# A change to a kernel

A Trainium2 kernel in Tile for eight cores. Each change is traced through the code before it is run; then its result is given, and at the end why.

## The inputs

From the reference program:

~~~python
kernel_name = 'mk_cond_seq_d2_seqx_r4_2e5cb8'
~~~

The reference program's inputs, by name, type and shape, before any split over the cores:

~~~text
x: bfloat16 [2, 1024, 256]
cond_2048: bfloat16 [2, 512]
mask_BxS_ff1: bfloat16 [2, 1024]
mask_BxSx1_fk1: bfloat16 [2, 1024, 1]
L0_cond_norm_w: bfloat16 [256]
L0_cond_norm_b: bfloat16 [256]
L0_cond_q_w: bfloat16 [256, 256]
L0_cond_q_b: bfloat16 [256]
L0_cond_k_w: bfloat16 [256, 256]
L0_cond_k_b: bfloat16 [256]
L0_cond_v_w: bfloat16 [256, 256]
L0_cond_v_b: bfloat16 [256]
L0_cond_emb_w: bfloat16 [512, 512]
L0_cond_emb_b: bfloat16 [512]
L0_cond_sb_norm_w: bfloat16 [256]
L0_cond_sb_norm_b: bfloat16 [256]
L0_cond_out_w: bfloat16 [256, 256]
L0_cond_out_b: bfloat16 [256]
L1_cond_ln_w: bfloat16 [256]
L1_cond_ln_b: bfloat16 [256]
L1_cond_Wq: bfloat16 [256, 256]
L1_cond_bq: bfloat16 [256]
L1_cond_Wk: bfloat16 [256, 256]
L1_cond_bk: bfloat16 [256]
L1_cond_Wv: bfloat16 [256, 256]
L1_cond_bv: bfloat16 [256]
L1_cond_W_emb: bfloat16 [512, 512]
L1_cond_b_emb: bfloat16 [512]
L1_cond_ln2_w: bfloat16 [256]
L1_cond_ln2_b: bfloat16 [256]
L1_cond_W_out: bfloat16 [256, 256]
L1_cond_b_out: bfloat16 [256]
~~~

## The kernel

This version passes the check below. Parts that the changes do not touch are left out, as marked.

~~~python
import ml_dtypes
import numpy as np
from concourse import bass, mybir
from concourse.kernels.custom_comms.operand import DstId, remote_transfer
from concourse.libnrt import PhysicalAddress, get_dma_mask_from_physical, logical_to_physical_core_id
AF = mybir.ActivationFunctionType
OP = mybir.AluOpType
AX = mybir.AxisListType
ET = mybir.EngineType
F32 = mybir.dt.float32
I32 = mybir.dt.int32
BF = mybir.dt.bfloat16
EPS = 1e-5
SHIFT = 24.0
GROUPS = [list(range(8))]
def input_shard_spec():
    return {
        "x": ("core_a", None, None),
        "cond_2048": ("core_a", None),
        "mask_BxS_ff1": ("core_a", None),
        "mask_BxSx1_fk1": ("core_a", None, None),
    }
def chip_of(arm):
    rank = arm.logical % 8
    phys = lambda r: logical_to_physical_core_id(arm.logical - rank + r, arm.node_id_4, trn_type="TRN2")
    assert phys(rank) == int(arm) % 128 and all(phys(r) // 8 == phys(rank) // 8 for r in range(8))
    return rank, phys(rank), phys
def run(*gens):
    res = [None] * len(gens)
    live = list(range(len(gens)))
    while live:
        for i in list(live):
            try:
                next(gens[i])
            except StopIteration as e:
                res[i] = e.value
                live.remove(i)
    return res
def stagger(first, second, extra):
    order = [(0, 1), (1, 1), (0, 2), (1, 1), (0, 1), (1, 1), (0, 8), (1, 5), (0, 1), (1, 3), (0, 1), (1, 3)]
    gens = [first, second]
    for j, (i, n) in enumerate(order):
        for _ in range(n):
            next(gens[i])
        if j == 10:
            extra()
    return run(first, second)
def kernel(tc, ins, outs):
    nc = tc.nc
# ... lines 50 to 64 left out
    ):
        def bank(name, dt=F32):
            return psm.tile([128, 512] if dt == F32 else [128, 1024], dt, name=name, tag="m")
        def abank(name, dt=F32):
            return psa.tile([128, 512] if dt == F32 else [128, 1024], dt, name=name, tag="acc")
        def sbank(name, dt=F32):
            return pss.tile([128, 1024] if dt == F32 else [128, 2048], dt, name=name, tag="s")
        wq = wp.tile([128, 2, 256], BF, name="wq")
        wk = wp.tile([128, 2, 256], BF, name="wk")
        wv = wp.tile([128, 2, 256], BF, name="wv")
        ct = wp.tile([128, 134], BF, name="ct")
# ... lines 76 to 79 left out
        ident, par, ind = ct[:, 0:128], ct[:, 128:130], ct[:, 130:134]
        xq = [wp.tile([128, 2, 256], BF, name=f"xq{i}") for i in range(4)]
        def xload(i):
            nc.sync.dma_start(out=xq[i][:], in_=x[0, bass.ds(((pid_sp + i) & 3) * 256, 256), :].rearrange("(t p) d -> p t d", p=128))
        xload(0)
        rows1 = wp.tile([6, 128], BF, name="rows1")
# ... lines 86 to 88 left out
        rowsm = wp.tile([8, 128], BF, name="rowsm")
# ... lines 90 to 93 left out
        def brow(name):
            t = wp.tile([128, 256], BF, name="b_" + name)
            nc.sync.dma_start(out=t[:], in_=ins[name][:].partition_broadcast(128))
            return t
# ... lines 98 to 100 left out
        rows2 = wp.tile([26, 128], BF, name="rows2")
# ... lines 102 to 110 left out
        m1row = wp.tile([2, 128], BF, name="m1row")
        nc.sync.dma_start(out=m1row[:], in_=ins["mask_BxSx1_fk1"][0, bass.ds((pid_sp & 3) * 256, 256), 0].rearrange("(t p) -> t p", p=128))
        def wload(name, nk):
            t = wp.tile([128, nk, ins[name].shape[1]], BF, name="w_" + name)
            nc.sync.dma_start(out=t[:], in_=pcv(ins[name][:, :]))
            return t
        we0 = wload("L0_cond_emb_w", 4)
        wo0 = wload("L0_cond_out_w", 2)
        ob0 = brow("L0_cond_out_b")
        we1 = wload("L1_cond_W_emb", 4)
        wk1 = wload("L1_cond_Wk", 2)
        wv1 = wload("L1_cond_Wv", 2)
        wq1 = wload("L1_cond_Wq", 2)
        bv1 = brow("L1_cond_bv")
        wo1 = wload("L1_cond_W_out", 2)
        bo1 = brow("L1_cond_b_out")
        zt = wp.tile([128, 512], BF, name="zt")
        nc.vector.memset(zt[:], 0.0)
        act0 = wp.tile([1, 1], F32, name="act0")
        nc.vector.memset(act0[:], 0.0)
        nc.scalar.activation(act0[:], act0[:], AF.Exp)
        vt = wp.tile([128, 8, 16, 17], BF, name="vt")
        v1 = wp.tile([128, 2, 8, 33], BF, name="v1")
        nc.gpsimd.memset(v1[:, :, :, 32:33], 1.0)
        def g_rstd(src, name):
            s6 = ap.tile([128, 6], F32, name="s6_" + name, tag="s6", bufs=4)
            mv = ap.tile([128, 2], F32, name="mv_" + name, tag="mv", bufs=8)
            ve = ap.tile([128, 1], F32, name="ve_" + name, tag="ve", bufs=4)
            hv = ap.tile([128, 1], F32, name="hv_" + name, tag="hv", bufs=4)
            yi = ap.tile([128, 1], I32, name="yi_" + name, tag="yi", bufs=4)
            nc.vector.bn_stats(s6[:], src)
            yield
            nc.vector.bn_aggr(mv[:], s6[:])
            yield
            nc.vector.tensor_scalar(ve[:], mv[:, 1:2], EPS, None, OP.add)
            yield
            nc.vector.tensor_scalar(hv[:], mv[:, 1:2], EPS, -0.5, OP.add, OP.mult)
            nc.vector.tensor_scalar(yi[:], ve[:].bitcast(I32), -0.5, float(0x5F3759DF), OP.mult, OP.add)
            yield
            y = yi[:].bitcast(F32)
            for it in range(2):
                a = ap.tile([128, 1], F32, name=f"na{it}_" + name, tag="na", bufs=4)
                y2 = ap.tile([128, 1], F32, name=f"ny{it}_" + name, tag=f"ny{it}", bufs=8)
                nc.vector.scalar_tensor_tensor(a[:], y, hv[:], y, OP.mult, OP.mult)
                yield
                nc.vector.scalar_tensor_tensor(y2[:], a[:], 1.5, y, OP.add, OP.mult)
                yield
                y = y2[:]
            return mv[:, 0:1], y
        def g_norm(src, name):
            mean, rs = yield from g_rstd(src, name)
            xh = ap.tile([128, 256], BF, name="xh_" + name, tag="xh", bufs=6)
            nc.vector.tensor_scalar(xh[:], src, mean, rs, OP.subtract, OP.mult)
            yield
            return xh
        def g_bn(srcs, name):
            T = len(srcs)
            mv = wp.tile([128, T, 2], F32, name="mvb_" + name)
            s6s = []
            for t in range(T):
                s6 = ap.tile([128, 6], F32, name=f"s6b_{name}{t}", tag="s6b", bufs=4)
                nc.vector.bn_stats(s6[:], srcs[t])
                s6s.append(s6)
                yield
            for t in range(T):
                nc.vector.bn_aggr(mv[:, t, :], s6s[t][:])
                yield
            return mv
        def pool_rstd(mv, T, name):
            sm = lambda n, dt=F32: wp.tile([128, T], dt, name=f"{n}_{name}")
# ... lines 181 to 194 left out
        def warm(n, name, cols=512):
            w = sbank("warm" + name)
            for _ in range(n):
                nc.tensor.matmul(w[:, 0:cols], lhsT=zt[:, 0:128], rhs=zt[:, 0:cols], start=True, stop=True)
# ... lines 199 to 201 left out
        qp = wp.tile([128, 2, 2, 8, 128], BF, name="qp")
        nc.vector.memset(qp[:, 0], 0.0)
        nc.gpsimd.memset(qp[:, 1], 0.0)
        kT = wp.tile([128, 2, 8, 128], BF, name="kT")
        parb = par.unsqueeze(2).to_broadcast([128, 2, 128])
        warm(6, "0")
        c1 = wp.tile([128, 6], F32, name="c1")
# ... lines 209 to 211 left out
        mcol = wp.tile([128, 8], F32, name="mcol")
        kw = wp.tile([128, 8], F32, name="kw")
        vbm = wp.tile([128, 8, 256], BF, name="vbm")
        xTo = [[wp.tile([128, 128], BF, name=f"xTo{t}{c}") for c in range(2)] for t in range(2)]
        def v_evac(m, pv):
            nc.vector.scalar_tensor_tensor(vt[:, m, :, 0:16], pv.rearrange("p (h d) -> p h d", h=16), mcol[:, m:m + 1], vbm[:, m, :].rearrange("p (h d) -> p h d", h=16), OP.mult, OP.add)
        def own_tp(t, xh, alloc, act):
            tp = [alloc(f"tpo{t}{c}", BF) for c in range(2)]
            for c in range(2):
                nc.tensor.transpose(tp[c][:, 0:128], xh[:, c * 128:c * 128 + 128], ident)
            if act:
                nc.scalar.activation(xTo[t][0][:], tp[0][:, 0:128], AF.Identity, bias=nb(0), scale=nw(0))
            else:
                nc.vector.tensor_scalar(xTo[t][0][:], tp[0][:, 0:128], nw(0), nb(0), OP.mult, OP.add)
            nc.scalar.activation(xTo[t][1][:], tp[1][:, 0:128], AF.Identity, bias=nb(1), scale=nw(1))
        def own_mm(t, c, w, p):
            for k in range(2):
                nc.tensor.matmul(p[:, 0:128], lhsT=w[:, k, c * 128:c * 128 + 128], rhs=xTo[t][k][:], start=k == 0, stop=k == 1)
        def own_qmm(t, c, alloc):
            pq = alloc(f"pqo{t}{c}")
            own_mm(t, c, wq, pq)
            return pq
        def own_qev(t, c, pq, split):
            q2 = ap.tile([128, 2, 128], BF, name=f"q2{t}{c}", tag="q2")
            nc.vector.scalar_tensor_tensor(q2[:], pq[:, 0:128].unsqueeze(1).to_broadcast([128, 2, 128]), qb(c), parb, OP.add, OP.mult)
            for i in range(4):
                o, s_ = qp[32 * i:32 * i + 32, t, c, 2 * i:2 * i + 2, :], q2[32 * i:32 * i + 32]
                if split[i] == "a":
                    nc.scalar.activation(o, s_, AF.Copy)
                else:
                    nc.vector.tensor_copy(o, s_)
        def own_q(t, c, alloc, split):
            own_qev(t, c, own_qmm(t, c, alloc), split)
        def own_vmm(t):
            pv = bank(f"pvo{t}")
            for k in range(2):
                nc.tensor.matmul(pv[:, 0:256], lhsT=xTo[t][k][:], rhs=wv[:, k, :], start=k == 0, stop=k == 1)
            return pv
        def own_vev(t, pv):
            v_evac(t, pv[:, 0:256])
        def g_c1():
            for _ in range(3):
                yield
            nc.vector.tensor_copy(c1[:], pt[:, 0:6])
        def masks():
            pm = abank("pt_m", BF)
            nc.tensor.transpose(pm[:, 0:8], rowsm[:], ident[0:8, 0:8])
            nc.vector.tensor_copy(mcol[:], pm[:, 0:8])
            nc.vector.tensor_scalar(kw[:], mcol[:], -1.0, 1.0e6, OP.add, OP.mult)
            nc.scalar.activation(kw[:], kw[:], AF.Exp)
        def masks2():
            nc.vector.tensor_tensor(mcol[:], mcol[:], kw[:], OP.mult)
            nc.gpsimd.tensor_copy(vt[:, :, :, 16], kw[:].unsqueeze(2).to_broadcast([128, 8, 16]))
            for m in range(2):
                nc.gpsimd.tensor_scalar(vbm[:, m, :], vb[:], mcol[:, m:m + 1], 0.0, OP.mult, OP.add)
        seq = [(p, t) for p, t in [(0, 0), (0, 1), (1, 0), (1, 1), (2, 0), (3, 0), (2, 1), (3, 1)]]
        units = [(t, 2 * p + ml, c) for p, t in seq for ml in range(2) for c in range(2)]
        NU = len(units)
# ... lines 270 to 272 left out
        def emit_s(k):
            t, m, c = units[k]
            s = sbank(f"s{k}").rearrange("p (j a n) -> p j a n", j=2, a=4)
            stile[k] = s
            for j in range(2):
                r = slice(64 * j, 64 * j + 64)
                nc.tensor.matmul(s[:, j], lhsT=kT[r, c, m, :], rhs=qp[r, t, c, 4 * j:4 * j + 4, :], start=True, stop=True)
        def emit_exp(k):
            s = stile.pop(k)
            pe = ap.tile([128, 8, 128], BF, name=f"p{k}", tag="pe", bufs=4)
            nc.scalar.activation(pe[:].rearrange("p a n -> p (a n)"), s.rearrange("p a b n -> p (a b n)"), AF.Exp, bias=-SHIFT)
            return pe
        def emit_pv(k, pe):
            t, m, c = units[k]
            if acc[t] is None:
                acc[t] = abank(f"acc{t}")
            seen[t] += 1
            for j in range(8):
                h = 8 * c + j
                nc.tensor.matmul(acc[t][:, 17 * h:17 * h + 17], lhsT=pe[:, j, :], rhs=vt[:, m, h, :], start=seen[t] == 1 and j == 0, stop=seen[t] >= 15, skip_group_check=True)
        def xh_of(p, mv, rs, o):
            xhs = []
            for t in range(2):
                xh = ap.tile([128, 256], BF, name=f"xh_p{p}{t}", tag="xh", bufs=6)
                nc.vector.tensor_scalar(xh[:], xq[p][:, t, :], mv[:, o + t, 0:1], rs[:, o + t:o + t + 1], OP.subtract, OP.mult)
                xhs.append(xh)
            return xhs
        def vbm_of(p):
            for t in range(2):
                nc.gpsimd.tensor_scalar(vbm[:, 2 * p + t, :], vb[:], mcol[:, 2 * p + t:2 * p + t + 1], 0.0, OP.mult, OP.add)
        def g_other(p):
            gb = g_bn([xq[p][:, t, :] for t in range(2)], f"p{p}")
            next(gb)
            next(gb)
            yield
            mv = run(gb)[0]
            rs = pool_rstd(mv, 2, f"p{p}")
            vbm_of(p)
            yield
            xhs = xh_of(p, mv, rs, 0)
            yield
            yield from g_pair(p, xhs)
        def g_pair(p, xhs):
            tp = bank(f"tp{p}", BF)
            v = tp[:, 0:512].rearrange("p (c t n) -> p c t n", c=2, t=2)
            for c in range(2):
                for t in range(2):
                    nc.tensor.transpose(v[:, c, t, :], xhs[t][:, c * 128:c * 128 + 128], ident)
            xt = ap.tile([128, 2, 256], BF, name=f"xt{p}", tag="xt")
            for c in range(2):
                nc.vector.tensor_scalar(xt[:, c, :], v[:, c].rearrange("p t n -> p (t n)"), nw(c), nb(c), OP.mult, OP.add)
            yield
            for c in range(2):
                pk = bank(f"pk{p}{c}")
                for k in range(2):
                    nc.tensor.matmul(pk[:, 0:256], lhsT=wk[:, k, c * 128:c * 128 + 128], rhs=xt[:, k, :], start=k == 0, stop=k == 1)
                nc.vector.tensor_copy(kT[:, c, 2 * p:2 * p + 2, :].rearrange("p t n -> p (t n)"), pk[:, 0:256])
            yield
            for t in range(2):
                pv = bank(f"pv{p}{t}")
                for k in range(2):
                    nc.tensor.matmul(pv[:, 0:256], lhsT=xt[:, k, t * 128:t * 128 + 128], rhs=wv[:, k, :], start=k == 0, stop=k == 1)
                v_evac(2 * p + t, pv[:, 0:256])
            yield
        xh0, xh1, _ = run(g_norm(xq[0][:, 0, :], "o0"), g_norm(xq[0][:, 1, :], "o1"), g_c1())
        own_tp(0, xh0, bank, False)
        gst = g_bn([xq[1][:, t, :] for t in range(2)], "p1")
        masks()
# ... lines 341 to 343 left out
        pk = sbank("pko00")
# ... lines 345 to 348 left out
        pk = bank("pko01")
# ... lines 350 to 369 left out
        xhp1 = xh_of(1, mv1, rs1, 0)
        vbm_of(1)
        c2 = wp.tile([128, 28], F32, name="c2")
        c2c = lambda k, c: c2[:, rix[k] + c:rix[k] + c + 1]
        m1c = c2[:, 26:28]
        sc = wp.tile([128, 4], BF, name="sc")
        kmb = wp.tile([128, 2], F32, name="kmb")
        m1k = wp.tile([128, 2], F32, name="m1k")
        k1w = wp.tile([128, 2], F32, name="k1w")
        vbm1 = wp.tile([128, 2, 256], BF, name="vbm1")
        r0 = wp.tile([128, 2, 256], F32, name="r0")
        halves = [wp.tile([128, 4], F32, name=f"hf{i}") for i in range(2)]
        def g_cond():
            pt = bank("pt_r2", BF)
            nc.tensor.transpose(pt[:, 0:26], rows2[:], ident[0:26, 0:26])
            nc.tensor.transpose(pt[:, 26:28], m1row[:], ident[0:2, 0:2])
            nc.vector.tensor_copy(c2[:], pt[:, 0:28])
            yield
            ctn = wp.tile([128, 4], F32, name="ctn")
            cc0 = c2[:, rix["cond"]:rix["cond"] + 4]
            nc.scalar.activation(ctn[:], cc0, AF.Tanh, scale=0.5)
            nc.vector.scalar_tensor_tensor(ctn[:], ctn[:], 1.0, cc0, OP.add, OP.mult)
            nc.vector.tensor_scalar(sc[:], ctn[:], 0.5, None, OP.mult)
            nc.vector.tensor_scalar(kmb[:], m1c, -1.0, 1.0e6, OP.add, OP.mult)
            for t in range(2):
                nc.gpsimd.tensor_scalar(vbm1[:, t, :], bv1[:], m1c[:, t:t + 1], 0.0, OP.mult, OP.add)
                nc.gpsimd.tensor_tensor(r0[:, t, :], xq[0][:, t, :], ob0[:], OP.add)
            yield
            for li, (we, kb, kw_, kb2) in enumerate([(we0, "L0_cond_emb_b", "L0_cond_sb_norm_w", "L0_cond_sb_norm_b"), (we1, "L1_cond_b_emb", "L1_cond_ln2_w", "L1_cond_ln2_b")]):
                pe_ = bank("pe_" + kb)
                for j in range(4):
                    for k in range(4):
                        nc.tensor.matmul(pe_[:, j:j + 1], lhsT=we[:, k, j * 128:j * 128 + 128], rhs=sc[:, k:k + 1], start=k == 0, stop=k == 3)
                    if j == 1:
                        yield
                e = wp.tile([128, 4], F32, name="e_" + kb)
                f = 1.0 if li else 0.5
                nc.vector.tensor_tensor(e[:], pe_[:, 0:4], c2[:, rix[kb]:rix[kb] + 4], OP.add)
                if not li:
                    nc.vector.tensor_scalar(e[:], e[:], 0.5, None, OP.mult)
                g = wp.tile([128, 2], F32, name="g_" + kb)
                nc.vector.tensor_scalar(g[:], e[:, 0:2], f, None, OP.add)
                hf = halves[li]
                nc.vector.tensor_tensor(hf[:, 0:2], g[:], c2[:, rix[kw_]:rix[kw_] + 2], OP.mult)
                nc.vector.tensor_tensor(hf[:, 2:4], g[:], c2[:, rix[kb2]:rix[kb2] + 2], OP.mult)
                nc.vector.tensor_tensor(hf[:, 2:4], hf[:, 2:4], e[:, 2:4], OP.add)
                yield
        def g_tail(yv, rz, H, half, resid, wo, name, dt_out, hidden=False, silu=False):
            dh = 256 // H
            yn = ap.tile([128, 256], F32, name="yn_" + name, tag="yn")
            nc.vector.tensor_tensor(yn[:].rearrange("p (h d) -> p h d", h=H), yv, rz.unsqueeze(2).to_broadcast([128, H, dh]), OP.mult)
            yield
            xh = yield from g_norm(yn[:], name)
            if hidden:
                v = [bank(f"tp{c}_" + name, BF)[:, 0:128] for c in range(2)]
            else:
                v = [sbank(f"tp{c}_" + name, BF)[:, 0:128] for c in range(2)]
            hs = ap.tile([128, 2, 128], BF, name="hs_" + name, tag="hs")
            for c in range(2):
                nc.tensor.transpose(v[c], xh[:, c * 128:c * 128 + 128], ident)
            yield
            if silu:
                for c in range(2):
                    nc.scalar.activation(hs[:, c], v[c], AF.Silu, bias=half[:, 2 + c:3 + c], scale=half[:, c:c + 1])
            elif hidden:
                th = ap.tile([128, 2, 128], F32, name="th_" + name, tag="th")
                u = ap.tile([128, 2, 128], F32, name="u_" + name, tag="u")
                for c in range(2):
                    nc.vector.tensor_scalar(u[:, c], v[c], half[:, c:c + 1], half[:, 2 + c:3 + c], OP.mult, OP.add)
                nc.scalar.activation(th[:], u[:], AF.Tanh)
                nc.vector.scalar_tensor_tensor(hs[:], th[:], 1.0, u[:], OP.add, OP.mult)
            else:
                th = ap.tile([128, 2, 128], F32, name="th_" + name, tag="th")
                u = ap.tile([128, 2, 128], F32, name="u_" + name, tag="u")
                nc.vector.tensor_scalar(u[:, 1], v[1], half[:, 1:2], half[:, 3:4], OP.mult, OP.add)
                nc.scalar.activation(th[:, 0], v[0], AF.Tanh, bias=half[:, 2:3], scale=half[:, 0:1])
                nc.scalar.activation(th[:, 1], v[1], AF.Tanh, bias=half[:, 3:4], scale=half[:, 1:2])
                nc.vector.tensor_scalar(u[:, 0], v[0], half[:, 0:1], half[:, 2:3], OP.mult, OP.add)
                for c in range(2):
                    nc.vector.scalar_tensor_tensor(hs[:, c], th[:, c], 1.0, u[:, c], OP.add, OP.mult)
            yield
            po = bank("po_" + name)
            for k in range(2):
                nc.tensor.matmul(po[:, 0:256], lhsT=hs[:, k, :], rhs=wo[:, k, :], start=k == 0, stop=k == 1)
            xo = ap.tile([128, 256], dt_out, name="xo_" + name, tag="xo_" + name)
            nc.vector.tensor_tensor(xo[:], po[:, 0:256], resid, OP.add)
            yield
            return xo
        rall = wp.tile([128, 50], F32, name="rall")
        def g_tail0(t, hidden):
            a = acc[t][:, 0:272].rearrange("p (h e) -> p h e", e=17)
            rz = rall[:, 16 * t:16 * t + 16]
            nc.vector.reciprocal(rz, a[:, :, 16])
            yield
            return (yield from g_tail(a[:, :, 0:16], rz, 16, halves[0], r0[:, t, :], wo0, f"t0{t}", F32, hidden))
        eqT = wp.tile([128, 2, 2, 128], BF, name="eqT")
        ek = wp.tile([128, 2, 256], BF, name="ek")
        r1 = wp.tile([128, 2, 256], F32, name="r1")
        rzq = rall[:, 32:48].rearrange("p (t h) -> p t h", t=2)
        attp = [None]
        x1 = [None, None]
        def g_front(t):
            name = f"f{t}"
            xh = yield from g_norm(x1[t][:], name)
            tp = [sbank(f"tp{c}_" + name, BF) for c in range(2)]
            xt = [ap.tile([128, 128], BF, name=f"xt{c}_" + name, tag=f"xt1{c}") for c in range(2)]
            for c in range(2):
                nc.tensor.transpose(tp[c][:, 0:128], xh[:, c * 128:c * 128 + 128], ident)
            yield
            if t == 0:
                nc.scalar.activation(xt[0][:], tp[0][:, 0:128], AF.Identity, bias=c2c("L1_cond_ln_b", 0), scale=c2c("L1_cond_ln_w", 0))
            else:
                nc.vector.tensor_scalar(xt[0][:], tp[0][:, 0:128], c2c("L1_cond_ln_w", 0), c2c("L1_cond_ln_b", 0), OP.mult, OP.add)
            nc.scalar.activation(xt[1][:], tp[1][:, 0:128], AF.Identity, bias=c2c("L1_cond_ln_b", 1), scale=c2c("L1_cond_ln_w", 1))
            yield
            pk = bank("pk1_" + name)
            pv = bank("pv1_" + name)
            for w, p in ((wk1, pk), (wv1, pv)):
                for k in range(2):
                    nc.tensor.matmul(p[:, 0:256], lhsT=xt[k][:], rhs=w[:, k, :], start=k == 0, stop=k == 1)
            nc.scalar.activation(ek[:, t, :], pk[:, 0:256], AF.Exp, bias=kmb[:, t:t + 1])
            yield
            nc.vector.scalar_tensor_tensor(v1[:, t, :, 0:32], pv[:, 0:256].rearrange("p (h d) -> p h d", h=8), m1c[:, t:t + 1], vbm1[:, t, :].rearrange("p (h d) -> p h d", h=8), OP.mult, OP.add)
            yield
            if attp[0] is None:
                attp[0] = abank("attp")
            for h in range(8):
                c, i = h // 4, h % 4
                nc.tensor.matmul(attp[0][32 * i:32 * i + 32, c * 33:c * 33 + 33], lhsT=ek[:, t, 32 * h:32 * h + 32], rhs=v1[:, t, h, :], start=t == 0 and c == 0, stop=t == 1, skip_group_check=True)
            yield
            return xt
        def g_q1(t, xt):
            for c in range(2):
                pq = sbank(f"pq1_{t}{c}")
                for k in range(2):
                    nc.tensor.matmul(pq[:, 0:128], lhsT=wq1[:, k, c * 128:c * 128 + 128], rhs=xt[k][:], start=k == 0, stop=k == 1)
                nc.scalar.activation(eqT[:, c, t, :], pq[:, 0:128], AF.Exp, bias=c2c("L1_cond_bq", c))
            yield
            pz = bank(f"pz{t}")
            for c in range(2):
                nc.tensor.matmul(pz[:, 4 * c:4 * c + 4], lhsT=eqT[:, c, t, :], rhs=ind, start=True, stop=True)
            nc.vector.reciprocal(rzq[:, t, :], pz[:, 0:8])
            nc.gpsimd.tensor_tensor(r1[:, t, :], x1[t][:], bo1[:], OP.add)
            yield
        def g_a():
            x1[0] = yield from g_tail0(0, True)
            return (yield from g_front(0))
        plan = {}
        def put(k0, g, n):
            for i in range(n):
                plan.setdefault(k0 + i, []).append(g)
        put(3, g_pair(1, xhp1), 3)
        g2, g3, gc = g_other(2), g_other(3), g_cond()
        for k, g in ((4, g2), (4, g2), (6, g3), (6, g3), (7, gc), (9, gc), (9, g2), (10, g2), (12, g2), (13, g2), (13, g3), (14, g3), (16, g3), (17, g3), (18, gc), (19, gc), (20, gc), (21, gc)):
            put(k, g, 1)
        allg = [wp.tile([128, 8, 256], BF, name=f"allg{t}") for t in range(2)]
        def fill(n, cols=384):
            w = bank("fill")
            for _ in range(n):
                nc.tensor.matmul(w[:, 0:cols], lhsT=zt[:, 0:128], rhs=zt[:, 0:cols], start=True, stop=True)
        def step(g, n=1):
            for _ in range(n):
                next(g)
        ga = None
        for k in range(NU):
# ... lines 535 to 538 left out
            for g in plan.get(k, []):
                next(g, None)
            if k == 22:
                for t in range(2):
                    nc.gpsimd.memset(allg[t][:], 0.0)
            if k == 23:
                ga = g_a()
                step(ga, 11)
            if k == 27:
                step(ga, 1)
            if k == 29:
                step(ga, 2)
            if k == 30:
                step(ga, 6)
            if k in (6, 8, 9, 10, 15) or 18 <= k <= 28:
                fill(1)
        def g_b():
            x1[1] = yield from g_tail0(1, False)
            return (yield from g_front(1))
        gb = g_b()
        for who, n in ((gb, 1), (ga, 1), (gb, 1), (ga, 2), (gb, 1), (ga, 1), (gb, 3), (ga, 1), (gb, 2), (ga, 1), (gb, 4), (ga, 1), (gb, 1), (ga, 1)):
            step(who, n)
        xt1 = run(gb, ga)
        att = wp.tile([128, 66], F32, name="att")
        nc.vector.tensor_copy(att[:], attp[0][:, 0:66])
        every = wp.tile([128, 4, 66], F32, name="every")
        with tc.collective(replica_groups=GROUPS, shared_outs=[every[:]], sems=1, alternate_barrier_sems=True) as cc:
            for arm in tc.SwitchCoreId([ET.Pool], n=256):
# ... lines 567 to 574 left out
                cc.remote_dma_fused(transfers)
            cc.wait_inc(cc.sems[0], 16, acquire=[every[:]])
        run(g_q1(0, xt1[1]), g_q1(1, xt1[0]))
        nc.scalar.activation(act0[:], act0[:], AF.Silu)
        asum = wp.tile([128, 2, 33], F32, name="asum")
        nc.vector.tensor_reduce(asum[:].rearrange("p a b -> p (a b)"), every[:].rearrange("p s f -> p f s"), axis=AX.X, op=OP.add)
        rk = rall[:, 48:50]
        nc.vector.reciprocal(rk, asum[:, :, 32])
        abd = wp.tile([128, 2, 128], BF, name="abd")
        indb = ind.unsqueeze(2).to_broadcast([128, 4, 32])
        def make_abd(asum, rk):
            for c in range(2):
                nc.vector.scalar_tensor_tensor(abd[:, c, :].rearrange("p (i l) -> p i l", i=4), asum[:, c, 0:32].unsqueeze(1).to_broadcast([128, 4, 32]), rk[:, c:c + 1], indb, OP.mult, OP.mult)
        make_abd(asum, rk)
        fl = wp.tile([1, 1], F32, name="fl")
        fall = wp.tile([1, 8, 1], F32, name="fall")
        fint = wp.tile([1, 1], I32, name="fint")
        onec = wp.tile([128, 1], BF, name="onec")
        nc.gpsimd.memset(onec[:], 1.0)
        def flag():
            cl = wp.tile([128, 50], F32, name="cl")
            ok = wp.tile([128, 50], F32, name="ok")
            okm = wp.tile([128, 1], BF, name="okm")
            nc.vector.tensor_scalar(cl[:], rall[:], 1e-30, 1e20, OP.max, OP.min)
            nc.vector.tensor_tensor(ok[:], cl[:], rall[:], OP.is_equal)
            nc.vector.tensor_reduce(okm[:], ok[:], axis=AX.X, op=OP.min)
            pf = bank("pf")
            nc.tensor.matmul(pf[0:1, 0:1], lhsT=okm[:], rhs=onec[:], start=True, stop=True)
            nc.vector.tensor_copy(fl[:], pf[0:1, 0:1])
            with tc.collective(replica_groups=GROUPS, shared_outs=[fall[:]], sems=1) as cc:
                inc = cc.remote_dma_broadcast_einops(fall[:], fl[:], remote_sem=cc.sems[0], repeat="R p f -> S p R f")
                cc.wait_inc(cc.sems[0], inc, acquire=[fall[:]])
        of = out.rearrange("b s d -> (b s) d").rearrange("(r t p) d -> t p r d", t=2, p=128)
        def g_out(t, pre="t"):
            py = abank(f"py{pre}{t}")
            for c in range(2):
                nc.tensor.matmul(py[:, c * 128:c * 128 + 128], lhsT=eqT[:, c, t, :], rhs=abd[:, c, :], start=True, stop=True)
            yield
            xo = yield from g_tail(py[:, 0:256].rearrange("p (h d) -> p h d", h=8), rzq[:, t, :], 8, halves[1], r1[:, t, :], wo1, f"{pre}1{t}", BF, silu=True)
            return xo
        def slow():
            pv_ = nc.vector.partition_id()
            pl = pv_ & 4
            onesr = wp.tile([1, 128], BF, name="onesr")
            nc.vector.memset(onesr[:], 1.0)
            mrow = wp.tile([128, 4, 256], BF, name="s_mrow")
            for i in range(4):
                nc.sync.dma_start(out=mrow[:, i, :], in_=ins["mask_BxS_ff1"][0, bass.ds(((pid_sp + i) & 3) * 256, 256)].partition_broadcast(128))
            m1b = wp.tile([128, 256], BF, name="s_m1b")
            nc.sync.dma_start(out=m1b[:], in_=ins["mask_BxSx1_fk1"][0, bass.ds((pid_sp & 3) * 256, 256), 0].partition_broadcast(128))
            bqb = brow("L1_cond_bq")
            mb = wp.tile([128, 1024], F32, name="s_mb")
            nc.vector.tensor_scalar(mb[:], mrow[:].rearrange("p a b -> p (a b)"), -1.0, 1.0e6, OP.add, OP.mult)
            mb1 = wp.tile([128, 256], F32, name="s_mb1")
            nc.vector.tensor_scalar(mb1[:], m1b[:], -1.0, 1.0e6, OP.add, OP.mult)
            kk = wp.tile([128, 2, 256], F32, name="s_kk")
            x1s = []
            for t in range(2):
                sacc = abank(f"s_acc{t}")
                z = ap.tile([128, 16], F32, name=f"s_z{t}", tag="s_z")
                for h in range(16):
# ... lines 636 to 640 left out
                    sm = ap.tile([128, 1024], F32, name=f"s_m{t}{h}", tag="s_m")
                    nc.vector.tensor_tensor(sm[:], ps[:], mb[:], OP.add)
                    mx = ap.tile([128, 1], F32, name=f"s_x{t}{h}", tag="s_x")
                    nc.vector.tensor_reduce(mx[:], sm[:], axis=AX.X, op=OP.max)
                    nc.vector.tensor_scalar(mx[:], mx[:], -1.0, None, OP.mult)
                    pe = ap.tile([128, 1024], BF, name=f"s_p{t}{h}", tag="s_p")
# ... lines 647 to 650 left out
                    pT = ap.tile([128, 8, 128], BF, name=f"s_pT{t}{h}", tag="s_pT")
# ... lines 652 to 654 left out
                rz = ap.tile([128, 16], F32, name=f"s_rz{t}", tag="s_rz")
                nc.vector.reciprocal(rz[:], z[:])
                x1s.append(run(g_tail(sacc[:, 0:256].rearrange("p (h e) -> p h e", e=16), rz[:], 16, halves[0], r0[:, t, :], wo0, f"s0{t}", F32, True))[0])
                xh = run(g_norm(x1s[t][:], f"s_f{t}"))[0]
                xt = [ap.tile([128, 128], BF, name=f"s_xt{t}{c}", tag=f"s_xt{c}") for c in range(2)]
                for c in range(2):
                    tp = bank(f"s_tp{t}{c}", BF)
                    nc.tensor.transpose(tp[:, 0:128], xh[:, c * 128:c * 128 + 128], ident)
                    nc.vector.tensor_scalar(xt[c][:], tp[:, 0:128], c2c("L1_cond_ln_w", c), c2c("L1_cond_ln_b", c), OP.mult, OP.add)
# ... lines 664 to 675 left out
                q = ap.tile([128, 8, 32], F32, name=f"s_q{t}", tag="s_q")
                nc.vector.tensor_tensor(q[:].rearrange("p h d -> p (h d)"), pq[:, 0:256], bqb[:], OP.add)
                qm = ap.tile([128, 8], F32, name=f"s_qm{t}", tag="s_qm")
                nc.vector.tensor_reduce(qm[:], q[:], axis=AX.X, op=OP.max)
                nc.vector.tensor_tensor(q[:], q[:], qm[:].unsqueeze(2).to_broadcast([128, 8, 32]), OP.subtract)
                eq = ap.tile([128, 256], BF, name=f"s_eq{t}", tag="s_eq")
# ... lines 682 to 688 left out
                nc.gpsimd.tensor_tensor(r1[:, t, :], x1s[t][:], bo1[:], OP.add)
            def exchange(dst, src):
                with tc.collective(replica_groups=GROUPS, shared_outs=[dst[:]], sems=1) as cc:
                    inc = cc.remote_dma_broadcast_einops(dst[:], src[:], remote_sem=cc.sems[0], repeat="R p f -> S p R f")
                    cc.wait_inc(cc.sems[0], inc, acquire=[dst[:]])
            km = wp.tile([128, 2], F32, name="s_km")
            nc.vector.tensor_reduce(km[:], kk[:], axis=AX.X, op=OP.max)
            kma = wp.tile([128, 8, 2], F32, name="s_kma")
            exchange(kma, km)
            kmx = wp.tile([128, 2], F32, name="s_kmx")
            nc.vector.tensor_reduce(kmx[:], kma[:, bass.ds(pl, 4), :].rearrange("p s f -> p f s"), axis=AX.X, op=OP.max)
            nc.vector.tensor_scalar(kmx[:], kmx[:], -1.0, None, OP.mult)
            ekT = wp.tile([128, 2, 256], BF, name="s_ekT")
# ... lines 702 to 712 left out
            sats = wp.tile([128, 66], F32, name="s_ats")
            nc.vector.tensor_copy(sats[:], sat[:, 0:66])
            sata = wp.tile([128, 8, 66], F32, name="s_ata")
            exchange(sata, sats)
            ss = wp.tile([128, 2, 33], F32, name="s_ss")
            nc.vector.tensor_reduce(ss[:].rearrange("p a b -> p (a b)"), sata[:, bass.ds(pl, 4), :].rearrange("p s f -> p f s"), axis=AX.X, op=OP.add)
            srk = wp.tile([128, 2], F32, name="s_rk")
# ... lines 720 to 722 left out
            sg = [wp.tile([128, 8, 256], BF, name=f"s_g{t}") for t in range(2)]
# ... lines 724 to 726 left out
        xos = stagger(g_out(0), g_out(1), flag)
        with tc.collective(replica_groups=GROUPS, shared_outs=[a_[:] for a_ in allg], sems=2, alternate_barrier_sems=True) as cc:
            for arm in tc.SwitchCoreId([ET.Pool], n=256):
                rank, src, phys = chip_of(arm)
# ... lines 731 to 735 left out
                if rank == 0:
                    for t in range(2):
                        cc.wait_inc(cc.sems[t], 8 * 8, acquire=[allg[t][:]])
        for t in range(2):
            (nc.sync if t else nc.scalar).dma_start(out=of[t], in_=allg[t][:])
        ftot = wp.tile([1, 1], F32, name="ftot")
# ... lines 742 to 747 left out
~~~

## The check

Each version is built for the chip and then run in the instruction-level simulator with its race detector on. The run must end, and the outputs must be finite and agree with the reference within bounds. A version can fail by a data race, a semaphore race, a deadlock, NaN or inf, wrong values, a read of memory that it has not written, or a refusal by the build. The simulator fills memory that was never written with NaN and refuses most reads of bytes that still belong to an earlier tile. Tile gives a tile its slot at its first write; tiles of one tag take their slots in the order in which the code first writes them, while other ready work may be reordered; a deadlock over slots is found when the kernel is built.

## Change 1, to the kernel above

~~~diff
--- before.py
+++ after.py
@@ -36,14 +36,12 @@
                 res[i] = e.value
                 live.remove(i)
     return res
-def stagger(first, second, extra):
-    order = [(0, 1), (1, 1), (0, 2), (1, 1), (0, 1), (1, 1), (0, 8), (1, 5), (0, 1), (1, 3), (0, 1), (1, 3)]
+def stagger(first, second, extras):
+    order = [(0, 3), (1, 2), (0, 1), (1, 1), (0, 1), (1, 1), (0, 1), (1, 1), (0, 1), (1, 1), (2, 1), (0, 1), (1, 1), (2, 1), (0, 1), (1, 1), (0, 1), (1, 1), (0, 1), (1, 1), (0, 3), (1, 3)]
     gens = [first, second]
-    for j, (i, n) in enumerate(order):
+    for i, n in order:
         for _ in range(n):
-            next(gens[i])
-        if j == 10:
-            extra()
+            extras.pop(0)() if i == 2 else next(gens[i])
     return run(first, second)
 def kernel(tc, ins, outs):
     nc = tc.nc
@@ -327,13 +325,13 @@
                 for k in range(2):
                     nc.tensor.matmul(pk[:, 0:256], lhsT=wk[:, k, c * 128:c * 128 + 128], rhs=xt[:, k, :], start=k == 0, stop=k == 1)
                 nc.vector.tensor_copy(kT[:, c, 2 * p:2 * p + 2, :].rearrange("p t n -> p (t n)"), pk[:, 0:256])
-            yield
+                yield
             for t in range(2):
                 pv = bank(f"pv{p}{t}")
                 for k in range(2):
                     nc.tensor.matmul(pv[:, 0:256], lhsT=xt[:, k, t * 128:t * 128 + 128], rhs=wv[:, k, :], start=k == 0, stop=k == 1)
                 v_evac(2 * p + t, pv[:, 0:256])
-            yield
+                yield
         xh0, xh1, _ = run(g_norm(xq[0][:, 0, :], "o0"), g_norm(xq[0][:, 1, :], "o1"), g_c1())
         own_tp(0, xh0, bank, False)
         gst = g_bn([xq[1][:, t, :] for t in range(2)], "p1")
@@ -392,7 +390,6 @@
             nc.vector.tensor_scalar(sc[:], ctn[:], 0.5, None, OP.mult)
             nc.vector.tensor_scalar(kmb[:], m1c, -1.0, 1.0e6, OP.add, OP.mult)
             for t in range(2):
-                nc.gpsimd.tensor_scalar(vbm1[:, t, :], bv1[:], m1c[:, t:t + 1], 0.0, OP.mult, OP.add)
                 nc.gpsimd.tensor_tensor(r0[:, t, :], xq[0][:, t, :], ob0[:], OP.add)
             yield
             for li, (we, kb, kw_, kb2) in enumerate([(we0, "L0_cond_emb_b", "L0_cond_sb_norm_w", "L0_cond_sb_norm_b"), (we1, "L1_cond_b_emb", "L1_cond_ln2_w", "L1_cond_ln2_b")]):
@@ -400,7 +397,7 @@
                 for j in range(4):
                     for k in range(4):
                         nc.tensor.matmul(pe_[:, j:j + 1], lhsT=we[:, k, j * 128:j * 128 + 128], rhs=sc[:, k:k + 1], start=k == 0, stop=k == 3)
-                    if j == 1:
+                    if j < 3:
                         yield
                 e = wp.tile([128, 4], F32, name="e_" + kb)
                 f = 1.0 if li else 0.5
@@ -414,6 +411,39 @@
                 nc.vector.tensor_tensor(hf[:, 2:4], g[:], c2[:, rix[kb2]:rix[kb2] + 2], OP.mult)
                 nc.vector.tensor_tensor(hf[:, 2:4], hf[:, 2:4], e[:, 2:4], OP.add)
                 yield
+        allg = [wp.tile([128, 8, 256], BF, name=f"allg{t}") for t in range(2)]
+        r01 = wp.tile([128, 2, 256], F32, name="r01")
+        mean256 = wp.tile([128, 128], BF, name="mean256")
+        nc.gpsimd.memset(mean256[:], 1.0 / 256)
+        lnbb = wp.tile([128, 2, 128], BF, name="lnbb")
+        wsc = {w: wp.tile([128, 2, 256], BF, name=f"wsc{w}") for w in "kv"}
+        wfc = {w: wp.tile([128, 2, 256], BF, name=f"wfc{w}") for w in "kv"}
+        bvf = wp.tile([128, 256], F32, name="bvf")
+        def g_fold():
+            for w, src in (("k", wk1), ("v", wv1)):
+                for c in range(2):
+                    nc.gpsimd.tensor_scalar(wsc[w][:, c, :], src[:, c, :], c2c("L1_cond_ln_w", c), 0.0, OP.mult, OP.add)
+            for c in range(2):
+                nc.gpsimd.tensor_copy(lnbb[:, c, :], c2c("L1_cond_ln_b", c).to_broadcast([128, 128]))
+            yield
+            for w in "kv":
+                pc = bank("pc_" + w)
+                for c in range(2):
+                    nc.tensor.matmul(pc[:, 0:256], lhsT=mean256[:], rhs=wsc[w][:, c, :], start=c == 0, stop=c == 1)
+                nc.vector.tensor_tensor(wfc[w][:], wsc[w][:], pc[:, 0:256].unsqueeze(1).to_broadcast([128, 2, 256]), OP.subtract)
+                yield
+            pb = bank("pb_v")
+            for c in range(2):
+                nc.tensor.matmul(pb[:, 0:256], lhsT=lnbb[:, c, :], rhs=wv1[:, c, :], start=c == 0, stop=c == 1)
+            nc.vector.tensor_tensor(bvf[:], pb[:, 0:256], bv1[:], OP.add)
+            yield
+            for t in range(2):
+                nc.gpsimd.tensor_scalar(vbm1[:, t, :], bvf[:], m1c[:, t:t + 1], 0.0, OP.mult, OP.add)
+            for t in range(2):
+                nc.gpsimd.tensor_tensor(r01[:, t, :], r0[:, t, :], bo1[:], OP.add)
+            for t in range(2):
+                nc.gpsimd.memset(allg[t][:], 0.0)
+            yield
         def g_tail(yv, rz, H, half, resid, wo, name, dt_out, hidden=False, silu=False):
             dh = 256 // H
             yn = ap.tile([128, 256], F32, name="yn_" + name, tag="yn")
@@ -454,14 +484,14 @@
             xo = ap.tile([128, 256], dt_out, name="xo_" + name, tag="xo_" + name)
             nc.vector.tensor_tensor(xo[:], po[:, 0:256], resid, OP.add)
             yield
-            return xo
+            return xo, po
         rall = wp.tile([128, 50], F32, name="rall")
         def g_tail0(t, hidden):
             a = acc[t][:, 0:272].rearrange("p (h e) -> p h e", e=17)
             rz = rall[:, 16 * t:16 * t + 16]
             nc.vector.reciprocal(rz, a[:, :, 16])
             yield
-            return (yield from g_tail(a[:, :, 0:16], rz, 16, halves[0], r0[:, t, :], wo0, f"t0{t}", F32, hidden))
+            return (yield from g_tail(a[:, :, 0:16], rz, 16, halves[0], r0[:, t, :], wo0, f"t0{t}", BF, hidden))
         eqT = wp.tile([128, 2, 2, 128], BF, name="eqT")
         ek = wp.tile([128, 2, 256], BF, name="ek")
         r1 = wp.tile([128, 2, 256], F32, name="r1")
@@ -470,26 +500,34 @@
         x1 = [None, None]
         def g_front(t):
             name = f"f{t}"
-            xh = yield from g_norm(x1[t][:], name)
-            tp = [sbank(f"tp{c}_" + name, BF) for c in range(2)]
-            xt = [ap.tile([128, 128], BF, name=f"xt{c}_" + name, tag=f"xt1{c}") for c in range(2)]
-            for c in range(2):
-                nc.tensor.transpose(tp[c][:, 0:128], xh[:, c * 128:c * 128 + 128], ident)
-            yield
+            x1b, po = x1[t]
+            xt = ap.tile([128, 2, 128], BF, name="xr_" + name, tag="xr")
             if t == 0:
-                nc.scalar.activation(xt[0][:], tp[0][:, 0:128], AF.Identity, bias=c2c("L1_cond_ln_b", 0), scale=c2c("L1_cond_ln_w", 0))
+                tp = bank("tp_" + name, BF)
+                for c in range(2):
+                    nc.tensor.transpose(tp[:, 128 * c:128 * c + 128], x1b[:, c * 128:c * 128 + 128], ident)
+                nc.vector.tensor_copy(xt[:].rearrange("p c n -> p (c n)"), tp[:, 0:256])
+                yield
+                nc.vector.tensor_tensor(r1[:, t, :], po[:, 0:256], r01[:, t, :], OP.add)
             else:
-                nc.vector.tensor_scalar(xt[0][:], tp[0][:, 0:128], c2c("L1_cond_ln_w", 0), c2c("L1_cond_ln_b", 0), OP.mult, OP.add)
-            nc.scalar.activation(xt[1][:], tp[1][:, 0:128], AF.Identity, bias=c2c("L1_cond_ln_b", 1), scale=c2c("L1_cond_ln_w", 1))
-            yield
+                tp = [sbank(f"tp{c}_" + name, BF) for c in range(2)]
+                for c in range(2):
+                    nc.tensor.transpose(tp[c][:, 0:128], x1b[:, c * 128:c * 128 + 128], ident)
+                for c in range(2):
+                    nc.scalar.activation(xt[:, c, :], tp[c][:, 0:128], AF.Copy)
+                yield
             pk = bank("pk1_" + name)
-            pv = bank("pv1_" + name)
-            for w, p in ((wk1, pk), (wv1, pv)):
+            pv = (sbank if t else bank)("pv1_" + name)
+            for w, p in (("k", pk), ("v", pv)):
                 for k in range(2):
-                    nc.tensor.matmul(p[:, 0:256], lhsT=xt[k][:], rhs=w[:, k, :], start=k == 0, stop=k == 1)
-            nc.scalar.activation(ek[:, t, :], pk[:, 0:256], AF.Exp, bias=kmb[:, t:t + 1])
-            yield
-            nc.vector.scalar_tensor_tensor(v1[:, t, :, 0:32], pv[:, 0:256].rearrange("p (h d) -> p h d", h=8), m1c[:, t:t + 1], vbm1[:, t, :].rearrange("p (h d) -> p h d", h=8), OP.mult, OP.add)
+                    nc.tensor.matmul(p[:, 0:256], lhsT=xt[:, k, :], rhs=wfc[w][:, k, :], start=k == 0, stop=k == 1)
+            yield
+            mean, rs = yield from g_rstd(x1b[:], name)
+            nc.scalar.activation(ek[:, t, :], pk[:, 0:256], AF.Exp, bias=kmb[:, t:t + 1], scale=rs)
+            rsm = ap.tile([128, 1], F32, name="rsm_" + name, tag="rsm")
+            nc.vector.tensor_tensor(rsm[:], rs, m1c[:, t:t + 1], OP.mult)
+            yield
+            nc.vector.scalar_tensor_tensor(v1[:, t, :, 0:32], pv[:, 0:256].rearrange("p (h d) -> p h d", h=8), rsm[:], vbm1[:, t, :].rearrange("p (h d) -> p h d", h=8), OP.mult, OP.add)
             yield
             if attp[0] is None:
                 attp[0] = abank("attp")
@@ -497,19 +535,31 @@
                 c, i = h // 4, h % 4
                 nc.tensor.matmul(attp[0][32 * i:32 * i + 32, c * 33:c * 33 + 33], lhsT=ek[:, t, 32 * h:32 * h + 32], rhs=v1[:, t, h, :], start=t == 0 and c == 0, stop=t == 1, skip_group_check=True)
             yield
-            return xt
-        def g_q1(t, xt):
-            for c in range(2):
-                pq = sbank(f"pq1_{t}{c}")
+            return mean, rs
+        def g_q1(t, mean, rs):
+            x1b, po = x1[t]
+            xh = ap.tile([128, 256], BF, name=f"xh_q{t}", tag="xh", bufs=6)
+            nc.vector.tensor_scalar(xh[:], x1b[:], mean, rs, OP.subtract, OP.mult)
+            if t:
+                nc.vector.tensor_tensor(r1[:, t, :], po[:, 0:256], r01[:, t, :], OP.add)
+            yield
+            tp = [sbank(f"tq{c}_{t}", BF) for c in range(2)]
+            xt = ap.tile([128, 2, 128], BF, name=f"xtq{t}", tag="xtq")
+            for c in range(2):
+                nc.tensor.transpose(tp[c][:, 0:128], xh[:, c * 128:c * 128 + 128], ident)
+            nc.vector.tensor_scalar(xt[:, 0], tp[0][:, 0:128], c2c("L1_cond_ln_w", 0), c2c("L1_cond_ln_b", 0), OP.mult, OP.add)
+            nc.scalar.activation(xt[:, 1], tp[1][:, 0:128], AF.Identity, bias=c2c("L1_cond_ln_b", 1), scale=c2c("L1_cond_ln_w", 1))
+            yield
+            for c in range(2):
+                pq = bank(f"pq1_{t}{c}")
                 for k in range(2):
-                    nc.tensor.matmul(pq[:, 0:128], lhsT=wq1[:, k, c * 128:c * 128 + 128], rhs=xt[k][:], start=k == 0, stop=k == 1)
+                    nc.tensor.matmul(pq[:, 0:128], lhsT=wq1[:, k, c * 128:c * 128 + 128], rhs=xt[:, k, :], start=k == 0, stop=k == 1)
                 nc.scalar.activation(eqT[:, c, t, :], pq[:, 0:128], AF.Exp, bias=c2c("L1_cond_bq", c))
             yield
-            pz = bank(f"pz{t}")
+            pz = sbank(f"pz{t}")
             for c in range(2):
                 nc.tensor.matmul(pz[:, 4 * c:4 * c + 4], lhsT=eqT[:, c, t, :], rhs=ind, start=True, stop=True)
             nc.vector.reciprocal(rzq[:, t, :], pz[:, 0:8])
-            nc.gpsimd.tensor_tensor(r1[:, t, :], x1[t][:], bo1[:], OP.add)
             yield
         def g_a():
             x1[0] = yield from g_tail0(0, True)
@@ -518,11 +568,15 @@
         def put(k0, g, n):
             for i in range(n):
                 plan.setdefault(k0 + i, []).append(g)
-        put(3, g_pair(1, xhp1), 3)
-        g2, g3, gc = g_other(2), g_other(3), g_cond()
-        for k, g in ((4, g2), (4, g2), (6, g3), (6, g3), (7, gc), (9, gc), (9, g2), (10, g2), (12, g2), (13, g2), (13, g3), (14, g3), (16, g3), (17, g3), (18, gc), (19, gc), (20, gc), (21, gc)):
+        put(4, g_pair(1, xhp1), 5)
+        g2, g3, gc, gw = g_other(2), g_other(3), g_cond(), g_fold()
+        order = [(4, g2), (4, g2), (6, g3), (6, g3), (7, gc), (9, gc), (9, g2)]
+        order += [(10, g2), (12, g2), (13, g2), (14, g2), (16, g2)]
+        order += [(14, g3), (15, g3), (17, g3), (18, g3), (19, g3), (20, g3)]
+        order += [(k, gc) for k in (21, 22, 23, 24, 25, 25, 26, 26)]
+        order += [(24, gw), (25, gw), (26, gw), (27, gw), (28, gw)]
+        for k, g in order:
             put(k, g, 1)
-        allg = [wp.tile([128, 8, 256], BF, name=f"allg{t}") for t in range(2)]
         def fill(n, cols=384):
             w = bank("fill")
             for _ in range(n):
@@ -538,9 +592,6 @@
             emit_pv(k, pe)
             for g in plan.get(k, []):
                 next(g, None)
-            if k == 22:
-                for t in range(2):
-                    nc.gpsimd.memset(allg[t][:], 0.0)
             if k == 23:
                 ga = g_a()
                 step(ga, 11)
@@ -549,16 +600,18 @@
             if k == 29:
                 step(ga, 2)
             if k == 30:
-                step(ga, 6)
+                step(ga, 1)
+            if k == 31:
+                step(ga, 10)
             if k in (6, 8, 9, 10, 15) or 18 <= k <= 28:
                 fill(1)
         def g_b():
             x1[1] = yield from g_tail0(1, False)
             return (yield from g_front(1))
         gb = g_b()
-        for who, n in ((gb, 1), (ga, 1), (gb, 1), (ga, 2), (gb, 1), (ga, 1), (gb, 3), (ga, 1), (gb, 2), (ga, 1), (gb, 4), (ga, 1), (gb, 1), (ga, 1)):
+        for who, n in ((gb, 11), (ga, 1), (gb, 1), (ga, 1), (gb, 1)):
             step(who, n)
-        xt1 = run(gb, ga)
+        st1 = run(gb, ga)
         att = wp.tile([128, 66], F32, name="att")
         nc.vector.tensor_copy(att[:], attp[0][:, 0:66])
         every = wp.tile([128, 4, 66], F32, name="every")
@@ -574,12 +627,14 @@
                     transfers.append(remote_transfer(dst_ids=[DstId(rid=to.rid, pnc=to.pnc)], dma_engine_mask=mask, remote_sem=cc.sems[0].sem, src=att[:], dst=every[:, rank & 3, :]))
                 cc.remote_dma_fused(transfers)
             cc.wait_inc(cc.sems[0], 16, acquire=[every[:]])
-        run(g_q1(0, xt1[1]), g_q1(1, xt1[0]))
+        run(g_q1(0, *st1[1]), g_q1(1, *st1[0]))
         nc.scalar.activation(act0[:], act0[:], AF.Silu)
         asum = wp.tile([128, 2, 33], F32, name="asum")
+        zs = wp.tile([128, 2], F32, name="zs")
+        nc.vector.tensor_reduce(zs[:], every[:].rearrange("p s (c e) -> p c e s", c=2)[:, :, 32, :], axis=AX.X, op=OP.add)
         nc.vector.tensor_reduce(asum[:].rearrange("p a b -> p (a b)"), every[:].rearrange("p s f -> p f s"), axis=AX.X, op=OP.add)
         rk = rall[:, 48:50]
-        nc.vector.reciprocal(rk, asum[:, :, 32])
+        nc.vector.reciprocal(rk, zs[:])
         abd = wp.tile([128, 2, 128], BF, name="abd")
         indb = ind.unsqueeze(2).to_broadcast([128, 4, 32])
         def make_abd(asum, rk):
@@ -591,16 +646,17 @@
         fint = wp.tile([1, 1], I32, name="fint")
         onec = wp.tile([128, 1], BF, name="onec")
         nc.gpsimd.memset(onec[:], 1.0)
+        cl = wp.tile([128, 50], F32, name="cl")
+        ok = wp.tile([128, 50], F32, name="ok")
+        nc.gpsimd.tensor_scalar(cl[:], rall[:], 1e-30, 1e20, OP.max, OP.min)
+        def flag0():
+            nc.vector.tensor_tensor(ok[:], cl[:], rall[:], OP.is_equal)
         def flag():
-            cl = wp.tile([128, 50], F32, name="cl")
-            ok = wp.tile([128, 50], F32, name="ok")
             okm = wp.tile([128, 1], BF, name="okm")
-            nc.vector.tensor_scalar(cl[:], rall[:], 1e-30, 1e20, OP.max, OP.min)
-            nc.vector.tensor_tensor(ok[:], cl[:], rall[:], OP.is_equal)
             nc.vector.tensor_reduce(okm[:], ok[:], axis=AX.X, op=OP.min)
             pf = bank("pf")
             nc.tensor.matmul(pf[0:1, 0:1], lhsT=okm[:], rhs=onec[:], start=True, stop=True)
-            nc.vector.tensor_copy(fl[:], pf[0:1, 0:1])
+            nc.scalar.activation(fl[:], pf[0:1, 0:1], AF.Copy)
             with tc.collective(replica_groups=GROUPS, shared_outs=[fall[:]], sems=1) as cc:
                 inc = cc.remote_dma_broadcast_einops(fall[:], fl[:], remote_sem=cc.sems[0], repeat="R p f -> S p R f")
                 cc.wait_inc(cc.sems[0], inc, acquire=[fall[:]])
@@ -611,7 +667,7 @@
                 nc.tensor.matmul(py[:, c * 128:c * 128 + 128], lhsT=eqT[:, c, t, :], rhs=abd[:, c, :], start=True, stop=True)
             yield
             xo = yield from g_tail(py[:, 0:256].rearrange("p (h d) -> p h d", h=8), rzq[:, t, :], 8, halves[1], r1[:, t, :], wo1, f"{pre}1{t}", BF, silu=True)
-            return xo
+            return xo[0]
         def slow():
             pv_ = nc.vector.partition_id()
             pl = pv_ & 4
@@ -629,6 +685,8 @@
             nc.vector.tensor_scalar(mb1[:], m1b[:], -1.0, 1.0e6, OP.add, OP.mult)
             kk = wp.tile([128, 2, 256], F32, name="s_kk")
             x1s = []
+            for t in range(2):
+                nc.gpsimd.tensor_scalar(vbm1[:, t, :], bv1[:], m1c[:, t:t + 1], 0.0, OP.mult, OP.add)
             for t in range(2):
                 sacc = abank(f"s_acc{t}")
                 z = ap.tile([128, 16], F32, name=f"s_z{t}", tag="s_z")
@@ -654,7 +712,7 @@
                         nc.tensor.matmul(sacc[:, 16 * h:16 * h + 16], lhsT=pT[:, m, :], rhs=vt[:, m, h, 0:16], start=h == 0 and m == 0, stop=m == 7, skip_group_check=True)
                 rz = ap.tile([128, 16], F32, name=f"s_rz{t}", tag="s_rz")
                 nc.vector.reciprocal(rz[:], z[:])
-                x1s.append(run(g_tail(sacc[:, 0:256].rearrange("p (h e) -> p h e", e=16), rz[:], 16, halves[0], r0[:, t, :], wo0, f"s0{t}", F32, True))[0])
+                x1s.append(run(g_tail(sacc[:, 0:256].rearrange("p (h e) -> p h e", e=16), rz[:], 16, halves[0], r0[:, t, :], wo0, f"s0{t}", F32, True))[0][0])
                 xh = run(g_norm(x1s[t][:], f"s_f{t}"))[0]
                 xt = [ap.tile([128, 128], BF, name=f"s_xt{t}{c}", tag=f"s_xt{c}") for c in range(2)]
                 for c in range(2):
@@ -724,7 +782,7 @@
             for t in range(2):
                 exchange(sg[t], sx[t])
                 nc.sync.dma_start(out=of[t], in_=sg[t][:])
-        xos = stagger(g_out(0), g_out(1), flag)
+        xos = stagger(g_out(0), g_out(1), [flag0, flag])
         with tc.collective(replica_groups=GROUPS, shared_outs=[a_[:] for a_ in allg], sems=2, alternate_barrier_sems=True) as cc:
             for arm in tc.SwitchCoreId([ET.Pool], n=256):
                 rank, src, phys = chip_of(arm)
~~~

### Trace

1. The hunks, in order:
- `stagger`: a new `order`; `extras` popped on index 2.
- `g_pair`: yields moved inside its loops (3 to 5); touches `kT`, `vt`, tags "xt" and "m".
- `g_cond`: the `vbm1` write leaves; each bank `pe_` now has 3 inner yields.
- `allg` moves up; `g_fold` adds `wsc`, `wfc`, `lnbb`, `mean256`, `bvf`, `r01`, banks `pc_*` and `pb_v`.
- `g_tail` returns `(xo, po)`; `g_tail0` output becomes BF.
- `g_front` uses raw `x1b`, `wfc`, `scale=rs`, `rsm`; `g_q1` gains the norm and transposes.
- The plan, the `ga`/`gb` steps, `zs`, `cl`/`ok`, `flag0`, `fl` on ScalarE, and `slow` edits.

2. Generator counts. `g_out` yields py 1, yn 2, `g_rstd` 3 to 10, xh 11, transposes 12, hs 13, xo 14. The new order gives the first generator 3+4+1+3+3 = 14 and the second 2+4+1+3+3 = 13. Neither reaches StopIteration inside `next`. The final `run(first, second)` gives the second its 14th step and collects both values. Index 2 occurs twice, and `[flag0, flag]` has two entries. `flag0` writes `ok` before `flag` reduces it.

3. `g_pair(1)` under `put(4, ..., 5)`: xt at k=4, kT c=0 at 5, kT c=1 at 6, vt m=2 at 7, m=3 at 8. Unit 8 is (t=0, m=2, c=0). `emit_pv(8)` precedes the plan of k=8, and m=2 was written at 7. `emit_pv(10)` takes m=3, written at 8. When is `emit_s(8)` issued? That line is left out. With a lead of two it falls at k=6, after kT c=0, and `emit_s(9)` falls at k=7, after c=1. No printed line shows a longer lead.

4. `g2` has 8 entries for 8 yields: k=4,4,9,10,12,13,14,16. That puts kT c=0 at 12, c=1 at 13, vt m=4 at 14, m=5 at 16. Units 16 and 18 first use m=4 and m=5; `emit_pv(18)` follows 16. `g3` has k=6,6,14,15,17,18,19,20: kT c=0 at 17, c=1 at 18, m=6 at 19, m=7 at 20. Unit 20 needs m=6 and unit 22 m=7. Under the same lead, `emit_s(16)` at 14, `emit_s(17)` at 15, `emit_s(20)` at 18 and `emit_s(21)` at 19 all follow their writes.

5. Tag "xt": `xt2` lives from 10 to 16, and `xt3` is first written at 15. Could one slot deadlock? `xt3` would wait for the `pv21` matmul. That matmul needs only `xt2`, `wv` and one "m" bank, while `tp3` holds another. It does not depend on `xt3`, so it may be scheduled ahead. No cycle.

6. `g_cond` has 10 yields and entries 7,9,21,22,23,24,25,25,26,26. `halves[0]` is complete at the sixth, k=24; `halves[1]` at k=26. `pe_` stays open over k=21 to 24 beside `fill`, one other bank at a time; at 25 it stands beside `pc_k` and then `fill`. Interleaved matmuls go to other tiles, hence other banks. Within `pe_`, column j finishes its k=3 matmul before column j+1's start, so clearing the bits loses no sum.

7. `g_fold` runs at 24 to 28. Its inputs: `c2` from k=7, `r0` from k=9, `wk1`, `wv1`, `bv1`, `bo1` by DMA, and `mean256` by its memset. `vbm1` and `r01` are written at 28. First readers: `r1` in ga's 16th step at k=31, and `v1` later. `allg` is cleared at 28, before any collective. GpSimd operands are all SBUF; `wfc` reads one PSUM tensor (`pc`) and one SBUF tensor on VectorE, within the one-PSUM-input rule of the Trainium skill's PSUM page.

8. Is the algebra equal? `mean256` times `wsc`, summed over both c, gives each column's mean over 256 inputs. Then x·(W−mean) = (x−mean(x))·W, and `rs` scales it afterwards. For v, `lnbb` contributes b·Wv, `bvf` adds bv, and `vbm1` applies the mask. `rsm` is rs·mask. For k, b·Wk is dropped: a constant over tokens per key column. It multiplies both columns 0..31 and the ones column 32 of `attp`, so `rk` cancels it. `kmb` remains an additive bias after the scale. Correct up to bf16 rounding of `x1b` and `wfc`.

9. `ga` now yields 14 in the tail, 15 transpose, 16 projections, 17 to 24 `g_rstd`, 25 ek, 26 v1, 27 attp. Steps: 11, 12, 14, 15 (k=30), 25 (k=31), then 26 and 27. `gb` takes 11, 12, 13 before `run`. So `attp` is opened by t=0, whose matmuls have `start` for c==0, and t=1 follows on TensorE.

10. Bank "m" lifetimes. `po_t00` and `tp_f0` take two; the copy frees `tp_f0` and the `r1` add frees `po_t00`, both written before `pk1_f0` and `pv1_f0`. For t=1, `po_t01` lives until `g_q1`; `pk1_f1` is the only later "m" tile before that, since `pv1_f1` and `tp*_f1` use `sbank`. In `g_q1` the `r1` add stands in phase one and `pq1` in phase three. Two "m" slots suffice. At k=27, `tp0_t00` and `tp1_t00` may hold both slots when `fill` is written. Their readers at k=29 depend only on the transposes and `halves[0]`; k=28 adds only GpSimd work. No cycle.

11. "s" tiles: `tp0`/`tp1` of t01 are released at hs, those of f1 by the ACT copies, `pv1_f1` at v1; then `tq0`/`tq1` per t, read in the same phase; `pz` is read at once. Two slots again suffice.

12. Do `mean` and `rs` survive until `g_q1`? Their tags "mv" and "ny1" have 8 slots, and only f0, f1, t00, t01 and two earlier names precede. `st1` is `[gb, ga]`, and `g_q1(0, *st1[1])` pairs t=0 with ga. `x1[t]` is a tuple wherever unpacked. `g_out` returns `xo[0]`; `slow` takes `[0][0]`.

13. `zs` views `every` as (c e), takes e=32, shape [128,2,4], and reduces to [128,2]: the same four addends as asum's column. `cl` on GpSimd reads `rall` columns 0-31, 32-47 and 48-49, all written above it. `fl` on ScalarE reads fp32 PSUM, permitted. The order of the collectives is unchanged.

14. `slow` is partly left out. The printed line rewrites `vbm1` with unfolded `bv1`, matching its own `xt`, which carries the LN bias. Space grows by 2048+256+512+2048+2048+1024 = 7936 bytes per partition in new named weights; the total cannot be formed.

15. Weighing: no printed line yields a fault. The riskiest access is `po_t01` held across the exchange, closed by `nc.vector.tensor_tensor(r1[:, t, :], po[:, 0:256], r01[:, t, :], OP.add)` before any `pq1` bank. Remaining doubt lies in the hidden score lead and bf16 rounding. The forecast is a pass.

Verdict before the run: it passes the check (chance of passing: 80 in 100).

### Result

The version passed the check.

## Why change 1 passed

A near version deadlocked:

~~~text
concourse.bass_interp.DeadlockException: Deadlock detected!
Tile tp1_t00_1012 (needed by I-1015, InstMatmult from kernel.py::459) is waiting for a slot of tag 'm' of pool 'psm' (bufs=2); all of that tag's slots are held by pe_L1_cond_b_emb_956, tp0_t00_1011.
If the tiles on a line above must be live at the same time, raise bufs= for their tag or give some of them another tag.
Core 0, ins I-1017, InstMatmult from kernel.py::583 deadlocked waiting for instruction I-1015, InstMatmult from kernel.py::459 to start in instruction I-1017
Core 0, ins I-1021, InstMatmult from kernel.py::277 deadlocked waiting for instruction I-1017, InstMatmult from kernel.py::583 to start in instruction I-1021
[cut]
~~~

From that version to this one:

~~~diff
--- before.py
+++ after.py
@@ -574,5 +574,5 @@
         order += [(10, g2), (12, g2), (13, g2), (14, g2), (16, g2)]
         order += [(14, g3), (15, g3), (17, g3), (18, g3), (19, g3), (20, g3)]
-        order += [(k, gc) for k in (21, 22, 23, 24, 25, 26, 27, 28)]
+        order += [(k, gc) for k in (21, 22, 23, 24, 25, 25, 26, 26)]
         order += [(24, gw), (25, gw), (26, gw), (27, gw), (28, gw)]
         for k, g in order:
~~~

The place that could most easily have broken is tag 'm' of pool 'psm', which has `bufs=2`. At k=27, `step(ga, 1)` runs the 12th `g_a` step, which writes `tp0_t00` and `tp1_t00`, two tiles of that tag. Any third tile still live there leaves no slot.

The line that keeps this right is `order += [(k, gc) for k in (21, 22, 23, 24, 25, 25, 26, 26)]`. `g_cond` opens the `pe_` bank of L1 in its first step at k=25. It writes the last column and reads the bank with the `e` add in its second step at k=26. The bank is then free before the pair.

The near version had `25, 26, 27, 28`. Column 3 and the `e` add came at k=28, after the pair was written. The message names this state: `tp1_t00_1012` waits, with `pe_L1_cond_b_emb_956` and `tp0_t00_1011` holding both slots. I-1017 and then I-1021 wait behind I-1015. The message is cut; the closing edge is likely that the last `pe_` matmuls stand behind those instructions. The deciding rule comes from the message and from Tile's stated behaviour: a slot is given at first write, in code order within a tag, and the holder must be releasable without the waiter. The near version was refused at build, so nothing reached a chip.

The trace in hindsight. Steps 6 and 10 decide it. Step 6 correctly puts `halves[1]` at k=26, and step 10 checks the pair at k=27, but neither joins them by saying that the L1 `pe_` bank must be gone by k=27. Step 15 names `po_t01` as the riskiest access instead.

Step 10 is false in "k=28 adds only GpSimd work": `18 <= k <= 28` also issues `fill(1)`, a matmul into an 'm' tile. The verdict is unaffected.

Steps 3 and 4 rest on a guessed lead of two for `emit_s`. Steps 5 and 11 rest on unprinted slot counts, and step 5 also on a guess about reordering. Step 14 has no space total. The pass settles these doubts as far as the simulator's check goes. Step 14's sum of 7936 bytes is added up correctly but leaves out the 8 bytes of the new tile `zs`. The other counts, including 14 and 13 steps, hold.

To carry over. When a change spreads a generator over more steps, list for each PSUM tag the tiles open at each loop index, and check that a bank spanning yields either gets its last write and read before another generator writes enough tiles of that tag to fill it, or is releasable without the waiter.
